# Feed-forward hidden-unit pipeline with bursty issue: merged in-place h1 ring, uneven unit slots, and a re-timed attention plan

A Trainium2 kernel in raw Bass, reviewed for correctness before it was run.

## The reference

~~~python
import numpy as np
import jax
import jax.numpy as jnp
def _softmax(x, axis=-1):
    return jax.nn.softmax(x, axis=axis)
def _gelu(x):
    return jax.nn.gelu(x, approximate=True)
def _silu(x):
    return jax.nn.silu(x)
def _sigmoid(x):
    return jax.nn.sigmoid(x)
def _layernorm(x, axis=-1, eps=1e-05):
    m = jnp.mean(x, axis=axis, keepdims=True)
    v = jnp.var(x, axis=axis, keepdims=True)
    return (x - m) / jnp.sqrt(v + eps)
def _scatter_add(tgt, idx, src, axis=0):
    return tgt.at[idx].add(src)
def _segment_sum(src, seg, n):
    return jax.ops.segment_sum(src, seg, n)
kernel_name = 'mk_metaformer_d1_conv_nhwc512_r4_25d84a'
def setup_inputs(seed: int=0):
    np.random.seed(seed)
    _w = jnp.asarray
    def _rec_inputs():
        import jax
        import jax.numpy as jnp
        _gk = jax.random.key(seed)
        x = -0.0001538 + 1 * jax.random.normal(jax.random.fold_in(_gk, 1), (16, 16, 48, 128), jnp.float32)
        return x
    x = _rec_inputs()
    def _L0_conv_setup():
        import jax, jax.numpy as jnp
        import numpy as np
        import math
        H = 8
        MAX_POS = 48
        MAX_PART = 16
        def _rel_bias(table, L, max_len):
            b = table[max_len - L:max_len + L - 1]
            idx = jnp.arange(L)
            rel = idx[None, :] - idx[:, None] + (L - 1)
            return jnp.transpose(b[rel], (2, 0, 1))
        key = jax.random.key(seed)
        ks = jax.random.split(key, 7)
        B, N, T, C = (16, 16, 48, 128)
        s = 0.02
        return {'x': jax.random.normal(ks[0], (B, N, T, C), jnp.float32), 'Wq': jax.random.normal(ks[1], (C, C), jnp.float32) * s, 'Wk': jax.random.normal(ks[2], (C, C), jnp.float32) * s, 'Wv': jax.random.normal(ks[3], (C, C), jnp.float32) * s, 'Wo': jax.random.normal(ks[4], (C, C), jnp.float32) * s, 'rel_pos_bias': jax.random.normal(ks[5], (2 * MAX_POS - 1, H), jnp.float32) * s, 'particle_rel_pos_bias': jax.random.normal(ks[6], (2 * MAX_PART - 1, H), jnp.float32) * s}
    _L0_conv_all = _L0_conv_setup()
    _L0_conv_in = {k: v for k, v in _L0_conv_all.items() if k in ('Wq', 'Wk', 'Wv', 'Wo', 'rel_pos_bias', 'particle_rel_pos_bias')}
    del _L0_conv_all
    def _L0_ffn_setup():
        import jax, jax.numpy as jnp
        import numpy as np
        K = 2
        key = jax.random.key(seed)
        ks = jax.random.split(key, 6)
        B, T, d, E, dff = (2, 512, 128, 8, 512)
        x = jax.random.normal(ks[0], (B, T, d), dtype=jnp.float32)
        Wg = jax.random.normal(ks[1], (d, E), dtype=jnp.float32) * 0.02
        W1 = jax.random.normal(ks[2], (E, d, dff), dtype=jnp.float32) * 0.02
        b1 = jnp.zeros((E, dff), dtype=jnp.float32)
        W2 = jax.random.normal(ks[3], (E, dff, d), dtype=jnp.float32) * 0.02
        b2 = jnp.zeros((E, d), dtype=jnp.float32)
        return {'x': x, 'Wg': Wg, 'W1': W1, 'b1': b1, 'W2': W2, 'b2': b2}
    _L0_ffn_all = _L0_ffn_setup()
    _L0_ffn_in = {k: v for k, v in _L0_ffn_all.items() if k in ('Wg', 'W1', 'b1', 'W2', 'b2')}
    del _L0_ffn_all
    return {'x': x, 'L0_conv_Wq': _L0_conv_in['Wq'], 'L0_conv_Wk': _L0_conv_in['Wk'], 'L0_conv_Wv': _L0_conv_in['Wv'], 'L0_conv_Wo': _L0_conv_in['Wo'], 'L0_conv_rel_pos_bias': _L0_conv_in['rel_pos_bias'], 'L0_conv_particle_rel_pos_bias': _L0_conv_in['particle_rel_pos_bias'], 'L0_ffn_Wg': _L0_ffn_in['Wg'], 'L0_ffn_W1': _L0_ffn_in['W1'], 'L0_ffn_b1': _L0_ffn_in['b1'], 'L0_ffn_W2': _L0_ffn_in['W2'], 'L0_ffn_b2': _L0_ffn_in['b2']}
def reference(x, L0_conv_Wq, L0_conv_Wk, L0_conv_Wv, L0_conv_Wo, L0_conv_rel_pos_bias, L0_conv_particle_rel_pos_bias, L0_ffn_Wg, L0_ffn_W1, L0_ffn_b1, L0_ffn_W2, L0_ffn_b2):
    import jax
    import jax.numpy as jnp
    def _L0_conv_ref(x, Wq, Wk, Wv, Wo, rel_pos_bias, particle_rel_pos_bias):
        import jax, jax.numpy as jnp
        import numpy as np
        import math
        H = 8
        MAX_POS = 48
        MAX_PART = 16
        def _rel_bias(table, L, max_len):
            b = table[max_len - L:max_len + L - 1]
            idx = jnp.arange(L)
            rel = idx[None, :] - idx[:, None] + (L - 1)
            return jnp.transpose(b[rel], (2, 0, 1))
        B, N, T, C = x.shape
        hd = C // H
        L = N * T
        xf = x.reshape(B, L, C)
        q = (xf @ Wq).reshape(B, L, H, hd).transpose(0, 2, 1, 3)
        k = (xf @ Wk).reshape(B, L, H, hd).transpose(0, 2, 1, 3)
        v = (xf @ Wv).reshape(B, L, H, hd).transpose(0, 2, 1, 3)
        att = jnp.einsum('bhqd,bhkd->bhqk', q, k) * (1.0 / math.sqrt(hd))
        att = att.reshape(B, H, N, T, N, T)
        bias_t = _rel_bias(rel_pos_bias, T, MAX_POS).reshape(1, H, 1, T, 1, T)
        bias_p = _rel_bias(particle_rel_pos_bias, N, MAX_PART).reshape(1, H, N, 1, N, 1)
        att = att + bias_t + bias_p
        causal = jnp.tril(jnp.ones((T, T), dtype=bool))
        att = jnp.where(causal[None, None, None, :, None, :], att, -jnp.inf)
        att = jax.nn.softmax(att.reshape(B, H, L, L), axis=-1)
        y = att @ v
        y = y.transpose(0, 2, 1, 3).reshape(B, L, C) @ Wo
        return y.reshape(B, N, T, C)
    def _L0_ffn_ref(x, Wg, W1, b1, W2, b2):
        import jax, jax.numpy as jnp
        import numpy as np
        K = 2
        logits = jnp.einsum('btd,de->bte', x, Wg)
        probs = jax.nn.softmax(logits, axis=-1)
        top_p, _top_i = jax.lax.top_k(probs, K)
        top_p = top_p / jnp.sum(top_p, axis=-1, keepdims=True)
        b2_sum = jnp.sum(b2, axis=0)
        out = jnp.zeros_like(x)
        for i in range(K):
            w_in = x * top_p[..., i:i + 1]
            h = jax.nn.gelu(jnp.einsum('btd,edf->ebtf', w_in, W1) + b1[:, None, None, :], approximate=False)
            out = out + jnp.einsum('ebtf,efd->btd', h, W2) + b2_sum
        return out
    def _gn(v, G=32, eps=1e-05):
        B_, H_, W_, C_ = v.shape
        g = v.reshape(B_, H_, W_, G, C_ // G)
        m = jnp.mean(g, axis=(1, 2, 4), keepdims=True)
        s = jnp.var(g, axis=(1, 2, 4), keepdims=True)
        return ((g - m) / jnp.sqrt(s + eps)).reshape(v.shape)
    def _ln_c(v, eps=1e-06):
        m = jnp.mean(v, axis=-1, keepdims=True)
        s = jnp.var(v, axis=-1, keepdims=True)
        return (v - m) / jnp.sqrt(s + eps)
    def _ln_t(v, eps=1e-05):
        m = jnp.mean(v, axis=-1, keepdims=True)
        s = jnp.var(v, axis=-1, keepdims=True)
        return (v - m) / jnp.sqrt(s + eps)
    def _to_tokens(v):
        B_, H_, W_, C_ = v.shape
        return v.reshape(B_, H_ * W_, C_)
    def _from_tokens(t, like):
        return t.reshape(like.shape)
    x = x + _L0_conv_ref(_ln_c(x), L0_conv_Wq, L0_conv_Wk, L0_conv_Wv, L0_conv_Wo, L0_conv_rel_pos_bias, L0_conv_particle_rel_pos_bias)
    t = _to_tokens(x)
    t = t + _L0_ffn_ref(_ln_t(t), L0_ffn_Wg, L0_ffn_W1, L0_ffn_b1, L0_ffn_W2, L0_ffn_b2)
    x = _from_tokens(t, x)
    return x
_drawn_inputs = setup_inputs
def setup_inputs(seed=0):
    import zlib
    import numpy as np
    out = dict(_drawn_inputs(seed))
    spreads = {'L0_ffn_b1': (0.0, 0.1), 'L0_ffn_b2': (0.0, 0.1)}
    factors = {'L0_conv_Wq': 8.0,
     'L0_conv_Wk': 8.0,
     'L0_conv_Wv': 8.0,
     'L0_conv_Wo': 8.0,
     'L0_conv_rel_pos_bias': 8.0,
     'L0_conv_particle_rel_pos_bias': 8.0,
     'L0_ffn_Wg': 8.0}
    for name, (base, spread) in spreads.items():
        noise = np.random.default_rng([zlib.crc32(name.encode()), seed]).standard_normal(out[name].shape)
        drawn = base * np.exp(spread * noise) if base else spread * noise
        out[name] = jnp.asarray(drawn.astype(out[name].dtype))
    for name, factor in factors.items():
        out[name] = (out[name] * factor).astype(out[name].dtype)
    return out
~~~

## The kernel before

This version passed the check below.

Parts that the change does not touch are left out, as marked.

~~~python
from contextlib import ExitStack
import concourse.bass as bass
from concourse import mybir
F32 = mybir.dt.float32
F32R = mybir.dt.float32r
BF16 = mybir.dt.bfloat16
I32 = mybir.dt.int32
ALU = mybir.AluOpType
ACT = mybir.ActivationFunctionType
AX = mybir.AxisListType
P = 128
BATCHES, PARTS, TIMES, C = 16, 16, 48, 128
HEADS, HD = 8, 16
TOK = PARTS * TIMES
TPT = P // PARTS
TILES = TOK // P
GH = 4
GROUPS = HEADS // GH
EXPERTS, DFF = 8, 512
FT = DFF // P
UNITS_PER_CHUNK = EXPERTS * FT
CHUNKS = 2
CT = TOK // CHUNKS
HT = TILES // CHUNKS
UNITS = CHUNKS * UNITS_PER_CHUNK
LAG = 4
NHS = 4
QCOLS = 512
ZW = 2688
NEG = -1e30
STACK_DMAS = 6
HALF = TOK // 2
QW = TOK + HALF
TIME_ROWS = (48, 79, 111)
PART_ROWS = (64, 96)
PART_N = PARTS - 1
MAX_ROW = 127
PAD = 2 * P
LN_EPS = (1e-6, 1e-5)
RSQRT_SEED = 1597463007.0
NEWTON = 3
Z_AT = {(0, 0): 0, (1, 0): 512, (2, 0): 896, (4, 1): 1152, (3, 0): 1408, (5, 1): 1536,
        (3, 1): 1664, (2, 1): 1920, (1, 1): 2176, (0, 1): 2432}
def attention_plan():
    def maxima(g, slots):
        return [(slot, "maxima", (g, n // 3, n % 3)) for n, slot in enumerate(slots)]
    plan = [(-5, "stats", 0), (-5, "seed", 0), (-4, "root", (0, 0)), (-4, "root", (0, 1)), (-4, "root", (0, 2)),
            (-3, "scale", (0, 0)), (-2, "scale", (0, 1)), (0, "turn", 0), (2, "query", 0), (2, "key", 0), (4, "value", 0)]
    plan += [(4, "stack", (0, hh)) for hh in range(GH)]
    plan += maxima(0, (8, 9, 10, 11, 12, 13, 14, 15, 16, 17, 18, 20)) + [(22, "rows", 0)]
    for hh in range(GH):
        plan += [(26, "scores", (0, hh, n)) for n in range(3)] + [(26, "stack", (1, hh))]
    plan += [(27, "mix", (0, 0)), (28, "mix", (0, 1))]
    late = [(30, "sums", 0), (32, "divide", 0)] + maxima(1, (31, 31, 32, 33, 34, 36, 36, 37, 38, 39, 39, 40))
    plan += sorted(late, key=lambda step: step[0]) + [(41, "rows", 1)]
    plan += [(44, "scores", (1, n // 3, n % 3)) for n in range(12)]
    plan += [(44, "mix", (1, 0)), (45, "mix", (1, 1)), (46, "sums", 1), (47, "divide", 1), (49, "project", 0), (50, "load", 1)]
    plan += [(50, "stats", 1), (51, "seed", 1), (51, "root", (1, 0)), (52, "root", (1, 1)), (52, "root", (1, 2)),
             (54, "scale", (1, 0)), (54, "scale", (1, 1)), (56, "turn", 1), (57, "gate", 0), (58, "weigh", 0),
             (60, "split", 0), (60, "split", 1)]
    return plan
PLAN = attention_plan()
WIDE_STEPS = ("turn", "query", "key", "value", "maxima", "rows", "scores", "sums", "divide", "project", "split")
NARROW_STEPS = ("mix", "gate")
WIDE = {(s, a): n for n, (s, a) in enumerate([(s, a) for _, s, a in PLAN if s in WIDE_STEPS])}
NARROW = {(s, a): n for n, (s, a) in enumerate([(s, a) for _, s, a in PLAN if s in NARROW_STEPS])}
assert len(WIDE) % 2 == 0
WPB = len(WIDE) // 2
NPB = len(NARROW)
VCHAIN = 2 * (5 + 3 * NEWTON) + 2
NH1 = 4
class Round:
    def __init__(self, eng, b):
        self.eng, self.b, self.base = eng, b, {}
    def at(self, per, n):
        if isinstance(self.b, int):
            return per * self.b + n
        if per not in self.base:
            self.base[per] = self.eng.snap(self.b * per)
        return self.base[per] + n
def window(ap, offset, dims):
    return bass.AP(ap.tensor, ap.offset + offset, [list(ap.ap[0])] + [list(d) for d in dims])
def build(nc, x, Wq, Wk, Wv, Wo, time_bias, part_bias, Wg, W1, b1, W2, b2, out):
    with ExitStack() as ctx:
        def sb(name, shape, dt=F32):
            return ctx.enter_context(nc.sbuf_tensor(name, shape, dt))
        def ps(name, shape):
            return ctx.enter_context(nc.psum_tensor(name, shape, F32))
        def sem(name):
            return ctx.enter_context(nc.semaphore(name))
        w1_hi = sb("w1_hi", [P, EXPERTS, DFF], F32R)
        w1_lo = sb("w1_lo", [P, EXPERTS, DFF], F32R)
        w2 = sb("w2", [P, EXPERTS * FT, C])
        b1_col = sb("b1_col", [P, EXPERTS * FT])
        b2_row = sb("b2_row", [P, C])
        wqkv = sb("wqkv", [P, 3, C])
# ... lines 97 to 107 left out
        val = sb("val", [P, TILES, HEADS, 2 * HD])
        stack = sb("stack", [P, HEADS * QW + GH * TOK], F32R)
        qst = stack[:, 0:HEADS * QW].rearrange("p (h t) -> p h t", h=HEADS)
        kst = stack[:, HEADS * QW:].rearrange("p (h t) -> p h t", h=GH)
        z = sb("z", [P, GH, ZW])
        maxes = sb("maxes", [P, GH * TILES])
        recip = sb("recip", [P, TILES, GH])
        max_rows = sb("max_rows", [GH * TILES, P])
        stats = act_t[:, 0:TILES * 6].rearrange("p (i s) -> p i s", s=6)
        moments = sb("moments", [P, TILES, 2])
        ln_v = sb("ln_v", [P, TILES])
        ln_i = sb("ln_i", [P, TILES], I32)
        ln_y = sb("ln_y", [P, TILES])
        ln_t = sb("ln_t", [P, TILES])
        sorted_l = halves[:, 3, QCOLS:QCOLS + 48].rearrange("p (i e) -> p i e", e=EXPERTS)
        gate_d = sb("gate_d", [P, TILES])
        gate_t = sb("gate_t", [P, TILES])
        gate_r = sb("gate_r", [P, TILES])
        top = sb("top", [P, TILES, 2])
        ratio = sb("ratio", [P, TILES, 2])
        x0_hi = sb("x0_hi", [P, TOK], F32R)
        x0_lo = sb("x0_lo", [P, TOK], F32R)
        ratio_b = sb("ratio_b", [P, TOK])
        res = sb("res", [P, TILES, C])
        h0 = sb("h0", [P, 2, CT])
        h1 = sb("h1", [P, NH1, CT])
        hsum = sb("hsum", [P, NHS, CT])
        outt = sb("outt", [P, HT, C])
        wide = [ps("wide0", [P, 1024]), ps("wide1", [P, 1024])]
        zps = [ps("zps0", [P, 512]), ps("zps1", [P, 512])]
        acc = ps("acc", [P, 512])
        narrow = ps("narrow", [P, 512])
        z_flat = z[:, :, :].rearrange("p g c -> p (g c)")
        spread = z_flat[:, 0:HEADS * (PAD + TOK)].rearrange("p (h t) -> p h t", h=HEADS)
        hot_stage = z_flat[0:48, 8192:8192 + P]
        t_tab = z_flat[0:40, 8320:8320 + TIMES * HEADS]
        t_hl = z_flat[0:40, 8704:8704 + TIMES * HEADS]
        p_tab = z_flat[64:111, 9088:9088 + PARTS * HEADS]
        p_first = z_flat[64:111, 9216:9216 + PARTS * HEADS]
        p_diff = z_flat[64:111, 9344:9344 + PARTS * HEADS]
        p_hl = z_flat[64:111, 9472:9472 + PARTS * HEADS]
        w1_stage = w2[:, :, :].rearrange("p e d -> p (e d)").rearrange("p (e f) -> p e f", f=DFF)
        ones = z_flat[0:1, 9600:9600 + P]
        b2_stage = z_flat[0:8, 9728:9728 + C]
# ... lines 152 to 190 left out
        h0_ready = sem("h0_ready")
        h1_ready = sem("h1_ready")
        hsum_ready = sem("hsum_ready")
        hsum_used = sem("hsum_used")
        out_ready = sem("out_ready")
        out_stored = sem("out_stored")
        block = ctx.enter_context(nc.Block())
        def rounds(eng, attention, unit, after, last=(), prepare=None):
            first = Round(eng, 0)
            for _, step, a in PLAN:
                attention(first, step, a)
                if prepare:
                    prepare(first, step, a)
            for slot, step, a in PLAN:
                if slot < 0:
                    attention(Round(eng, 1), step, a)
            for m in range(LAG):
                unit(first, m)
            def slots(this, following, ahead):
                def steps(k, late):
                    for r, start in ((following, 0), (ahead, UNITS)):
                        for slot, step, a in PLAN if r else ():
                            if slot + start == k and (step in last) == late:
                                attention(r, step, a)
                for k in range(UNITS):
                    steps(k, False)
                    if k + LAG < UNITS:
                        unit(this, k + LAG)
                    elif following:
                        unit(following, k + LAG - UNITS)
                    after(this, k)
                    steps(k, True)
            with eng.Fori(0, BATCHES - 1) as f:
                slots(Round(eng, f), Round(eng, f + 1), Round(eng, f + 2))
            slots(Round(eng, BATCHES - 1), None, None)
        def wide_at(r, step, a):
            n = WIDE[step, a]
            return n % 2, r.at(WPB, n // 2), r.at(WPB, n // 2 + 1)
        def taken(r, step, a):
            n = WIDE[step, a]
            return wide_free[n % 2], r.at(WPB, n // 2 + 1)
        @block.sync
        def _(sp):
            def load_x(b):
                for tl in range(TPT):
# ... lines 236 to 241 left out
            for to in PART_ROWS:
                sp.dma_start(kst[to:to + PART_N, :, :].bitcast(F32).rearrange("p h (i t) -> p (h i) t", t=P),
                             window(hot_stage[32:32 + PART_N, :], 0, [[0, GH * TILES], [1, P]])).then_inc(hots_placed, 16)
            for n, row in enumerate(TIME_ROWS):
                for to in (row, row + TPT):
                    sp.dma_start(window(kst[to:to + TPT, :, :].bitcast(F32), n * P, [[HALF, 2 * GH], [1, P]]),
# ... lines 248 to 250 left out
            def prepare(r, step, a):
                if (step, a) == ("value", 0):
                    sp.wait_ge(times_spread, 1)
                    sp.wait_ge(parts_spread, GROUPS)
                    sp.wait_ge(pool_set, POOL_SET)
                    for n, to in enumerate(TIME_ROWS):
                        for half in range(2):
                            rows, src = slice(to + half * TPT, to + (half + 1) * TPT), spread[32 * half:32 * half + TPT]
                            at = PAD - n * P
                            sp.dma_start(qst[rows, :, 0:TOK].bitcast(F32), src[:, :, at:at + TOK]).then_inc(bias_placed, 16)
                            sp.dma_start(qst[rows, :, TOK:QW].bitcast(F32), src[:, :, at:at + HALF]).then_inc(bias_placed, 16)
                    for h in range(HEADS):
                        c = h % GH
# ... lines 264 to 267 left out
                elif (step, a) == ("mix", (1, 1)):
                    sp.wait_ge(w1_low, 2)
                    sp.dma_start(w2[:, :, :], W2.rearrange("e (t p) d -> p (e t) d", p=P)).then_inc(w2_loaded, 16)
            def attention(r, step, a):
                if step == "load":
                    following = (r.b + 1) % BATCHES if isinstance(r.b, int) else sp.snap((r.b + 1) & (BATCHES - 1))
                    sp.wait_ge(*taken(r, "project", 0))
                    sp.sem_inc(sp_met, 1)
                    load_x(following)
                elif step == "stack":
                    g, hh = a
                    h = g * GH + hh
                    if g == 0:
                        if hh == 0:
                            sp.wait_ge(*taken(r, "key", 0))
                    else:
                        n = WIDE["scores", (0, hh, 2)]
# ... lines 285 to 287 left out
                    for n, (q, k) in enumerate(((0, 2), (1, 2), (0, 3))):
                        to = slice(n * HD, (n + 1) * HD)
                        sp.dma_start(window(stack[to, :].bitcast(F32), to_q, [[to_k - to_q, 2], [1, TOK]]),
                                     window(halves[rows, q, :], 0, [[(k - q) * TOK, 2], [1, TOK]])).then_inc(stack_loaded[hh], 16)
                    for n, q in enumerate((0, 1, 0)):
                        sp.dma_start(qst[n * HD:(n + 1) * HD, h, TOK:QW].bitcast(F32),
                                     halves[rows, q, HALF:TOK]).then_inc(stack_loaded[hh], 16)
                elif step == "rows":
                    sp.wait_ge(*taken(r, "rows", a))
                    for hh in range(GH):
                        row = qst[MAX_ROW:MAX_ROW + 1, a * GH + hh, :].bitcast(F32).rearrange("p (i t) -> p i t", t=P)
# ... lines 299 to 301 left out
            def after(r, k):
                if k % UNITS_PER_CHUNK == UNITS_PER_CHUNK - 1:
                    c = k // UNITS_PER_CHUNK
                    sp.wait_ge(out_ready, r.at(CHUNKS, c + 1 + 1))
                    for tl in range(TPT):
                        dst = out[r.b].rearrange("n (i t) c -> t n i c", t=TPT)[tl]
                        sp.dma_start(dst[:, c * HT:(c + 1) * HT, :],
                                     outt[tl * PARTS:(tl + 1) * PARTS, :, :]).then_inc(out_stored, 16)
            sp.sem_inc(out_stored, 16)
            rounds(sp, attention, lambda r, m: None, after, prepare=prepare)
            sp.wait_ge(x_loaded, 16 * TPT * (BATCHES + 1))
            sp.wait_ge(out_stored, 16 * (TPT * CHUNKS * BATCHES + 1))
        @block.gpsimd
        def _(pool):
# ... lines 316 to 319 left out
            done = 0
            for buf, value in cleared:
                if done:
                    pool.wait_ge(pool_set, done)
                pool.memset(buf, value).then_inc(pool_set, 1)
                done += 1
            hots = [(ident[:, :], 0, [[-1, P]]), (pick[:, :], -HD, [[-32, GH]])]
            times, parts = [[-1, TPT], [0, PARTS]], [[0, TPT], [-1, PARTS]]
            hots += [(hot_stage[0:TPT, :], 0, times), (hot_stage[32:32 + PART_N, :], 1, parts)]
            for buf, base, pattern in hots:
                if len(pattern) == 2:
                    buf = buf.rearrange("p (a b) -> p a b", a=pattern[0][1])
                pool.wait_ge(pool_set, done)
                pool.affine_select(out=buf, in_=buf, compare_op=ALU.not_equal, fill=1.0, base=base,
                                   pattern=pattern, channel_multiplier=1).then_inc(pool_set, 1)
                done += 1
            assert done == POOL_SMALL
            pool.wait_ge(biases_loaded, 16 * BIAS_LOADS)
            for row in (0, 32):
                v = t_tab[row:row + TPT, :].rearrange("p (m h) -> p m h", h=HEADS)
                pool.affine_select(out=v, in_=v, compare_op=ALU.is_ge, fill=NEG, base=TIMES - 1,
                                   pattern=[[-1, TIMES], [0, HEADS]], channel_multiplier=-1).then_inc(tables_masked, 1)
            for buf, value in later:
                pool.wait_ge(pool_set, done)
                pool.memset(buf, value).then_inc(pool_set, 1)
                done += 1
            assert done == POOL_SET
            pool.sem_inc(hsum_ready, NH1)
            def unit(r, m):
                pool.wait_ge(h1_ready, r.at(UNITS, m + 1))
                pool.wait_ge(hsum_used, r.at(UNITS, m + 1))
                pool.tensor_tensor(hsum[:, m % NHS, :], h0[:, m % 2, :], h1[:, m % NH1, :],
                                   ALU.add).then_inc(hsum_ready, 1)
            def prepare(r, step, a):
                if (step, a) == ("value", 0):
                    for a in range(2):
                        pool.wait_ge(w1_high, a + 1)
                        part = slice(a * EXPERTS // 2, (a + 1) * EXPERTS // 2)
                        pool.tensor_tensor(w1_lo[:, part, :], w1_stage[:, part, :], w1_hi[:, part, :],
                                           ALU.subtract).then_inc(w1_low, 1)
            rounds(pool, lambda r, step, a: None, unit, lambda r, k: None, prepare=prepare)
        @block.scalar
        def _(act):
            times = bass.AP(time_bias.tensor, time_bias.offset, [[HEADS, TPT], [HEADS, TIMES], [1, HEADS]])
            parts = bass.AP(part_bias.tensor, part_bias.offset + HEADS, [[HEADS, PART_N], [HEADS, PARTS], [1, HEADS]])
            first_part = bass.AP(part_bias.tensor, part_bias.offset, [[0, PART_N], [HEADS, PARTS], [1, HEADS]])
            for row in (0, 32):
# ... lines 367 to 371 left out
            act.wait_ge(setup_filled, 1)
            act.copy(b1_col[:, :], narrow[:, 0:EXPERTS * FT]).then_inc(act_set, 1)
            act.wait_ge(setup_filled, 2)
            act.copy(b2_row[:, :], acc[:, 0:C]).then_inc(act_set, 1)
            act.sem_inc(h0_ready, 2)
            def attention(r, step, a):
                if step in WIDE_STEPS:
                    s, _, filled = wide_at(r, step, a)
                    w = wide[s]
                if step == "turn":
                    act.wait_ge(wide_filled[s], filled)
                    act.copy(act_t[:, :], w[:, 0:TOK]).then_inc(wide_free[s], 1)
                elif step in ("query", "key"):
                    n, scale = (0, HD ** -0.5) if step == "query" else (2, 1.0)
                    act.wait_ge(wide_filled[s], filled)
                    act.activation(halves[:, n, :].bitcast(F32R), w[:, 0:TOK], ACT.Copy, scale=scale).then_inc(high_ready, 1)
                elif step == "value":
                    act.wait_ge(wide_filled[s], filled)
                    act.copy(val[:, :, :, 0:HD], w[:, 0:TOK].rearrange("p (i h d) -> p i h d", h=HEADS, d=HD)
                             ).then_inc(wide_free[s], 1)
                elif step == "rows":
                    act.wait_ge(wide_filled[s], filled)
                    act.activation(max_rows[:, :].bitcast(F32R), w[0:GH * TILES, 0:P], ACT.Copy,
                                   scale=-1.0).then_inc(wide_free[s], 1)
                elif step == "scores":
                    g, hh, part = a
                    act.wait_ge(wide_filled[s], filled)
                    if not (g == 0 and isinstance(r.b, int) and r.b == 0) and hh == 0 and part == 0:
                        n = NARROW["mix", (1 - g, 1)]
                        act.wait_ge(narrow_filled, r.at(NPB, n + 1 - (NPB if g == 0 else 0)))
                    z0, z1 = ((0, 896), (896, 1664), (1664, ZW))[part]
                    act.activation(z[:, hh, z0:z1], w[:, 0:z1 - z0], ACT.Exp).then_inc(wide_free[s], 1)
                elif step == "mix":
                    g, qc = a
                    n = NARROW[step, a]
                    cols = QCOLS if qc == 0 else TOK - QCOLS
                    act.wait_ge(narrow_filled, r.at(NPB, n + 1))
                    if g == 1:
                        act.wait_ge(*taken(r, "divide", 0))
                    act.copy(mixed[:, qc * QCOLS:qc * QCOLS + cols], narrow[:, 0:cols]).then_inc(narrow_free, 1)
                elif step == "gate":
                    act.wait_ge(gate_shifted, r.at(1, 1))
                    act.activation(gate_t[:, :], gate_d[:, :], ACT.Tanh, scale=0.5).then_inc(gate_exped, 1)
                elif step == "split":
                    act.wait_ge(wide_filled[s], filled)
                    if not (isinstance(r.b, int) and r.b == 0):
                        act.wait_ge(z_filled, r.at(UNITS, (a + 1) * UNITS_PER_CHUNK - UNITS))
                        act.wait_ge(z1_ready, r.at(UNITS, (a + 1) * UNITS_PER_CHUNK - UNITS + 2))
                    act.copy(x0_hi[:, a * CT:(a + 1) * CT], w[:, 0:CT]).then_inc(split_high, 1)
                    act.copy(ratio_b[:, a * CT:(a + 1) * CT], w[:, 512:512 + CT]).then_inc(split_high, 1)
            def unit(r, m):
                j = m % UNITS_PER_CHUNK
                act.wait_ge(hsum_ready, r.at(UNITS, m - 1 + NH1))
                act.wait_ge(z1_ready, r.at(UNITS, m + 1 + 2))
                act.activation(h0[:, m % 2, :], zps[m % 2][:, 0:CT], ACT.Gelu, bias=b1_col[:, j:j + 1]).then_inc(h0_ready, 1)
                act.activation(h1[:, m % NH1, :], h1[:, m % NH1, :], ACT.Gelu, bias=b1_col[:, j:j + 1]).then_inc(h1_ready, 1)
            def prepare(r, step, a):
                if (step, a) == ("value", 0):
                    for a in range(2):
                        part = slice(a * EXPERTS // 2, (a + 1) * EXPERTS // 2)
                        act.wait_ge(w1_loaded, 16 * EXPERTS)
                        act.copy(w1_hi[:, part, :], w1_stage[:, part, :]).then_inc(w1_high, 1)
            act.wait_ge(pool_set, POOL_SMALL)
            act.wait_ge(tables_masked, 2)
            for row in (0, 32):
                act.copy(t_hl[row:row + TPT, :].bitcast(F32R), t_tab[row:row + TPT, :]).then_inc(tables_high, 1)
            act.wait_ge(parts_less, 2)
            for row in (0, 32):
                act.copy(p_hl[row:row + PART_N, :].bitcast(F32R), p_diff[row:row + PART_N, :]).then_inc(tables_high, 1)
            act.wait_ge(tables_low, 2)
            for g in range(GROUPS):
# ... lines 443 to 445 left out
            act.wait_ge(act_set, 2)
            rounds(act, attention, unit, lambda r, k: None, prepare=prepare)
        @block.vector
        def _(vec):
            def prepare(r, step, a):
                if (step, a) == ("scale", (0, 1)):
                    vec.tensor_copy(spread[0:40, :, PAD:PAD + TOK].rearrange("p h (t n) -> p h t n", n=PARTS),
                                    window(t_hl, (TIMES - 1) * HEADS, [[1, HEADS], [-HEADS, TIMES], [0, PARTS]])
                                    ).then_inc(times_spread, 1)
            vec.wait_ge(biases_loaded, 16 * BIAS_LOADS)
            for row in (0, 32):
                rows = slice(row, row + PART_N)
                vec.tensor_tensor(p_diff[rows, :], p_tab[rows, :], p_first[rows, :], ALU.subtract).then_inc(parts_less, 1)
            vec.wait_ge(tables_high, 2)
            vec.tensor_tensor(t_hl[32:32 + TPT, :].bitcast(F32R), t_tab[32:32 + TPT, :], t_hl[32:32 + TPT, :],
# ... lines 461 to 464 left out
            vec.wait_ge(tables_low, 2)
            vec.sem_inc(z1_ready, 2)
            vec.sem_inc(out_ready, 1)
            chain = [0]
            def attention(r, step, a):
# ... lines 470 to 478 left out
                if step == "stats":
# ... lines 480 to 482 left out
                    else:
                        vec.wait_ge(*taken(r, "project", 0))
                    for i in range(TILES):
                        ins = vec.bn_stats(stats[:, i, :], src[:, i, :])
# ... lines 487 to 530 left out
                elif step == "divide":
# ... lines 532 to 535 left out
                    vec.tensor_tensor(mixed_n[a][:, 0:TOK], mixed[:, :], w[:, 0:TOK], ALU.mult).then_inc(wide_free[s], 1)
                elif step == "project":
                    vec.wait_ge(wide_filled[s], filled)
                    vec.tensor_tensor(xs[:, :, :], w[:, 0:TOK].rearrange("p (i c) -> p i c", c=C),
                                      x_in[:, :, :], ALU.add).then_inc(wide_free[s], 1)
                elif step == "gate":
                    n = NARROW[step, a]
                    vec.wait_ge(narrow_filled, r.at(NPB, n + 1))
                    vec.sem_inc(vec_met, 1)
                    for i in range(TILES):
                        ins = vec.max(sorted_l[:, i, :], narrow[:, i * EXPERTS:(i + 1) * EXPERTS])
# ... lines 547 to 549 left out
                elif step == "weigh":
# ... lines 551 to 557 left out
                    ins.then_inc(xn_ready, 1)
                    assert chain[0] == VCHAIN
                elif step == "split":
                    vec.wait_ge(split_high, r.at(4, 2 * a + 2))
                    ins = vec.tensor_tensor(x0_lo[:, a * CT:(a + 1) * CT], w[:, 0:CT], x0_hi[:, a * CT:(a + 1) * CT],
                                            ALU.subtract)
                    ins.then_inc(wide_free[s], 1)
                    if not (isinstance(r.b, int) and r.b == 0) and a == 0:
                        vec.wait_ge(out_ready, r.at(CHUNKS, 1 - CHUNKS + 1))
                    if a == 0:
                        residual(r, 0)
                    elif isinstance(r.b, int) and r.b == 0:
                        residual(r, 1)
            def residual(r, c):
                ts = slice(c * HT, (c + 1) * HT)
                vec.tensor_tensor(res[:, ts, :], xs[:, ts, :], window(b2_row[:, :], 0, [[0, HT], [1, C]]),
                                  ALU.add).then_inc(res_ready, 1)
            def unit(r, m):
                c = m // UNITS_PER_CHUNK
                vec.wait_ge(z_filled, r.at(UNITS, m + 1))
                vec.wait_ge(hsum_ready, r.at(UNITS, m + 1))
                vec.tensor_tensor(h1[:, m % NH1, :], zps[m % 2][:, 0:CT], ratio_b[:, c * CT:(c + 1) * CT],
                                  ALU.mult).then_inc(z1_ready, 1)
            def after(r, k):
                if k % UNITS_PER_CHUNK == UNITS_PER_CHUNK - 1:
                    c = k // UNITS_PER_CHUNK
                    vec.wait_ge(hsum_used, r.at(UNITS, k + 1 + NHS))
                    vec.wait_ge(out_stored, r.at(16 * TPT * CHUNKS, 16 * (TPT * c + 1)))
                    vec.wait_ge(res_ready, r.at(CHUNKS, CHUNKS))
                    vec.tensor_tensor(outt[:, :, :], acc[:, 0:CT].rearrange("p (i c) -> p i c", c=C),
                                      res[:, c * HT:(c + 1) * HT, :], ALU.add).then_inc(out_ready, 1)
                    if c == 1 and not isinstance(r.b, int):
                        vec.wait_ge(out_ready, r.at(CHUNKS, CHUNKS + 1))
                        residual(r, 1)
            rounds(vec, attention, unit, after, last=("stats", "seed", "root", "scale"), prepare=prepare)
        @block.tensor
        def _(pe):
            pe.wait_ge(pool_set, POOL_SMALL)
            pe.wait_ge(rows_staged, 16 * 2)
            pe.transpose(narrow[:, 0:EXPERTS * FT], b1_stage, ident[0:32, 0:32]).then_inc(setup_filled, 1)
            pe.matmul(acc[:, 0:C], twos, b2_stage, start=True, stop=True).then_inc(setup_filled, 1)
            pe.wait_ge(weights_loaded, 16 * WEIGHT_DMAS)
            pe.wait_ge(act_set, 2)
            def prepare(r, step, a):
                if (step, a) == ("value", 0):
                    pe.wait_ge(pool_set, POOL_SET)
                    pe.wait_ge(hots_placed, 16 * HOT_DMAS)
                    pe.wait_ge(parts_spread, GROUPS)
                    pe.wait_ge(bias_placed, 16 * BIAS_DMAS)
                elif (step, a) == ("divide", 1):
                    pe.wait_ge(wo_loaded, 16 * HEADS)
                elif (step, a) == PLAN[-1][1:]:
                    pe.wait_ge(w1_low, 2)
                    pe.wait_ge(w2_loaded, 16)
            pe.sem_inc(hsum_used, NHS)
            def attention(r, step, a):
                if step in WIDE_STEPS:
                    s, free, _ = wide_at(r, step, a)
                    w = wide[s]
                    if not (isinstance(free, int) and free <= 0):
                        pe.wait_ge(wide_free[s], free)
                if step in NARROW_STEPS:
                    free = r.at(NPB, NARROW[step, a])
                    if not (isinstance(free, int) and free <= 0):
                        pe.wait_ge(narrow_free, free)
                if step == "turn":
                    pe.wait_ge(xn_ready, r.at(5, 2 * (a + 1)))
                    for i in range(TILES):
                        ins = pe.transpose(w[:, i * P:(i + 1) * P], xn[:, i, :], ident[:, :])
                    ins.then_inc(wide_filled[s], 1)
                elif step in ("query", "key"):
                    pe.wait_ge(*taken(r, "turn", 0))
                    n = 0 if step == "query" else 1
                    pe.matmul(w[:, 0:512], wqkv[:, n, :], act_t[:, 0:512], start=True, stop=True)
                    pe.matmul(w[:, 512:TOK], wqkv[:, n, :], act_t[:, 512:TOK], start=True,
                              stop=True).then_inc(wide_filled[s], 1)
                elif step == "value":
                    for i in range(TILES):
                        ins = pe.matmul(w[:, i * P:(i + 1) * P], act_t[:, i * P:(i + 1) * P], wqkv[:, 2, :],
                                        start=True, stop=True)
                    ins.then_inc(wide_filled[s], 1)
                elif step == "maxima":
                    g, hh, part = a
                    if part == 0:
# ... lines 642 to 648 left out
                    ins.then_inc(wide_filled[s], 1)
                elif step == "rows":
                    pe.wait_ge(*taken(r, "maxima", (a, GH - 1, 2)))
                    pe.transpose(w[0:GH * TILES, 0:P], maxes[:, :], ident[:, :]).then_inc(wide_filled[s], 1)
                elif step == "scores":
# ... lines 654 to 663 left out
                elif step == "mix":
# ... lines 665 to 668 left out
                    for n, (i, q0) in enumerate(tiles):
                        for hh in range(GH):
                            if n == 0 and qc == 0:
                                pe.wait_ge(*taken(r, "scores", (g, hh, 2)))
                            at = Z_AT[i, qc]
                            ins = pe.matmul(narrow[32 * hh:32 * hh + 32, q0:width], val[:, i, g * GH + hh, :],
                                            z[:, hh, at:at + width - q0], start=(n == 0), stop=(n == len(tiles) - 1))
                    ins.then_inc(narrow_filled, 1)
                elif step == "sums":
                    pe.wait_ge(narrow_free, r.at(NPB, NARROW["mix", (a, 1)] + 1))
                    for i in range(TILES):
                        ins = pe.matmul(w[:, i * GH:(i + 1) * GH], mixed[:, i * P:(i + 1) * P], pick[:, :], start=True, stop=True)
                    ins.then_inc(wide_filled[s], 1)
                elif step == "divide":
                    pe.wait_ge(*taken(r, "sums", a))
                    for i in range(TILES):
                        for hh in range(GH):
                            ins = pe.matmul(w[32 * hh:32 * hh + 32, i * P:(i + 1) * P], recip[:, i, hh:hh + 1].broadcast_to([P, 32]),
                                            ident[:, :], start=True, stop=True)
                    ins.then_inc(wide_filled[s], 1)
                elif step == "project":
                    pe.wait_ge(*taken(r, "divide", 1))
                    for i in range(TILES):
                        for g in range(GROUPS):
# ... lines 693 to 695 left out
                elif step == "gate":
                    pe.wait_ge(*taken(r, "turn", 1))
                    for i in range(TILES):
                        ins = pe.matmul(narrow[:, i * EXPERTS:(i + 1) * EXPERTS], act_t[:, i * P:(i + 1) * P], wg[:, :],
                                        start=True, stop=True)
                    ins.then_inc(narrow_filled, 1)
                elif step == "split":
                    pe.wait_ge(xn_ready, r.at(5, 5))
                    for n in range(HT):
# ... lines 705 to 708 left out
                    ins.then_inc(wide_filled[s], 1)
            def unit(r, m):
                c, j = divmod(m, UNITS_PER_CHUNK)
                e, t = divmod(j, FT)
                if j == 0:
                    pe.wait_ge(*taken(r, "split", c))
                pe.wait_ge(h0_ready, r.at(UNITS, m + 1))
                cols = slice(c * CT, (c + 1) * CT)
                zp = zps[m % 2][:, 0:CT]
                hi, lo = w1_hi[:, e, t * P:(t + 1) * P], w1_lo[:, e, t * P:(t + 1) * P]
                pe.matmul(zp, lo, x0_hi[:, cols], start=True, stop=False)
                pe.matmul(zp, hi, x0_lo[:, cols], start=False, stop=False)
                pe.matmul(zp, hi, x0_hi[:, cols], start=False, stop=True).then_inc(z_filled, 1)
            def after(r, k):
                c, j = divmod(k, UNITS_PER_CHUNK)
                pe.wait_ge(hsum_ready, r.at(UNITS, k + 1 + NH1))
                if j == 0:
                    pe.wait_ge(out_ready, r.at(CHUNKS, c + 1))
                for n in range(HT):
                    ins = pe.matmul(acc[:, n * P:(n + 1) * P], hsum[:, k % NHS, n * P:(n + 1) * P], w2[:, j, :],
                                    start=(j == 0 and n == 0), stop=(j == UNITS_PER_CHUNK - 1), skip_group_check=True)
                ins.then_inc(hsum_used, 1)
            rounds(pe, attention, unit, after, prepare=prepare)
WEIGHT_DMAS = 4
POOL_KEYS = 14
POOL_SMALL = 12
POOL_SET = 16
BIAS_LOADS = 6
BIAS_DMAS = 4 * len(TIME_ROWS)
HOT_DMAS = 3 + 2 * len(TIME_ROWS)
_INS = ["x", "L0_conv_Wq", "L0_conv_Wk", "L0_conv_Wv", "L0_conv_Wo", "L0_conv_rel_pos_bias",
        "L0_conv_particle_rel_pos_bias", "L0_ffn_Wg", "L0_ffn_W1", "L0_ffn_b1", "L0_ffn_W2", "L0_ffn_b2"]
def kernel(**inputs):
    import numpy as np
    import concourse.bacc as bacc
# ... lines 744 to 746 left out
    for name in _INS:
        a = np.ascontiguousarray(inputs[name])
        arrays[f"in_{name}"] = a
        args.append(nc.dram_tensor(f"in_{name}", a.shape, mybir.dt.from_np(a.dtype), kind="ExternalInput").ap())
    args.append(nc.dram_tensor("out_dram", (BATCHES, PARTS, TIMES, C), F32, kind="ExternalOutput").ap())
    build(nc, *args)
    r = run_bass_kernel_spmd(nc, [arrays], core_ids=[0])
    return r.results[0]["out_dram"]
~~~

## The change

The change groups each attention score phase into a burst of six slots in which no feed-forward unit is started, so that ScalarE can run the exponentials back to back. Twelve earlier slots start two units each, which builds the lead that the burst uses up. To hold the longer lead, `hsum` is dropped. The GpSimd sum is written in place into `h1`, a ring of ten places whose turn lengths (10, then 9 six times) add up to the 64 units of a round, so places stay compile-time constants. VectorE now reuses a place once TensorE has consumed its previous unit, tracked by `hsum_used` with a starting credit of `UNITS`.

~~~diff
--- before.py
+++ after.py
@@ -23,9 +23,12 @@
 CT = TOK // CHUNKS
 HT = TILES // CHUNKS
 UNITS = CHUNKS * UNITS_PER_CHUNK
 LAG = 4
-NHS = 4
+BURSTS = (20, 41)
+BURST = 6
+DOUBLE = (6, 8, 10, 12, 14, 16, 27, 29, 31, 33, 35, 37)
+RING = 10
 QCOLS = 512
 ZW = 2688
 NEG = -1e30
 STACK_DMAS = 6
@@ -43,22 +46,26 @@
         (3, 1): 1664, (2, 1): 1920, (1, 1): 2176, (0, 1): 2432}
 def attention_plan():
     def maxima(g, slots):
         return [(slot, "maxima", (g, n // 3, n % 3)) for n, slot in enumerate(slots)]
+    def scores(g, at):
+        return [(at + n // 2, "scores", (g, n // 3, n % 3)) for n in range(3 * GH)]
     plan = [(-5, "stats", 0), (-5, "seed", 0), (-4, "root", (0, 0)), (-4, "root", (0, 1)), (-4, "root", (0, 2)),
-            (-3, "scale", (0, 0)), (-2, "scale", (0, 1)), (0, "turn", 0), (2, "query", 0), (2, "key", 0), (4, "value", 0)]
-    plan += [(4, "stack", (0, hh)) for hh in range(GH)]
-    plan += maxima(0, (8, 9, 10, 11, 12, 13, 14, 15, 16, 17, 18, 20)) + [(22, "rows", 0)]
-    for hh in range(GH):
-        plan += [(26, "scores", (0, hh, n)) for n in range(3)] + [(26, "stack", (1, hh))]
+            (-3, "scale", (0, 0)), (-2, "scale", (0, 1)), (0, "turn", 0), (1, "query", 0), (2, "key", 0), (3, "value", 0)]
+    plan += [(3, "stack", (0, hh)) for hh in range(GH)]
+    plan += maxima(0, (6, 7, 8, 9, 10, 11, 12, 13, 14, 15, 16, 16)) + [(17, "rows", 0)]
+    for n, step in enumerate(scores(0, BURSTS[0])):
+        plan.append(step)
+        if n % 3 == 2:
+            plan.append((step[0], "stack", (1, n // 3)))
     plan += [(27, "mix", (0, 0)), (28, "mix", (0, 1))]
-    late = [(30, "sums", 0), (32, "divide", 0)] + maxima(1, (31, 31, 32, 33, 34, 36, 36, 37, 38, 39, 39, 40))
-    plan += sorted(late, key=lambda step: step[0]) + [(41, "rows", 1)]
-    plan += [(44, "scores", (1, n // 3, n % 3)) for n in range(12)]
-    plan += [(44, "mix", (1, 0)), (45, "mix", (1, 1)), (46, "sums", 1), (47, "divide", 1), (49, "project", 0), (50, "load", 1)]
-    plan += [(50, "stats", 1), (51, "seed", 1), (51, "root", (1, 0)), (52, "root", (1, 1)), (52, "root", (1, 2)),
+    late = [(30, "sums", 0), (32, "divide", 0)] + maxima(1, (28, 29, 29, 30, 31, 32, 33, 34, 34, 35, 36, 37))
+    plan += sorted(late, key=lambda step: step[0]) + [(38, "rows", 1)]
+    plan += scores(1, BURSTS[1])
+    plan += [(47, "mix", (1, 0)), (48, "mix", (1, 1)), (49, "sums", 1), (50, "divide", 1), (51, "project", 0), (51, "load", 1)]
+    plan += [(51, "stats", 1), (52, "seed", 1), (52, "root", (1, 0)), (53, "root", (1, 1)), (53, "root", (1, 2)),
              (54, "scale", (1, 0)), (54, "scale", (1, 1)), (56, "turn", 1), (57, "gate", 0), (58, "weigh", 0),
-             (60, "split", 0), (60, "split", 1)]
+             (60, "split", 0), (62, "split", 1)]
     return plan
 PLAN = attention_plan()
 WIDE_STEPS = ("turn", "query", "key", "value", "maxima", "rows", "scores", "sums", "divide", "project", "split")
 NARROW_STEPS = ("mix", "gate")
@@ -67,9 +74,18 @@
 assert len(WIDE) % 2 == 0
 WPB = len(WIDE) // 2
 NPB = len(NARROW)
 VCHAIN = 2 * (5 + 3 * NEWTON) + 2
-NH1 = 4
+NH0 = 4
+FIRSTS = [0 if any(b <= k < b + BURST for b in BURSTS) else 2 if k in DOUBLE else 1 for k in range(UNITS)]
+assert sum(FIRSTS) == UNITS
+def ring_places():
+    turns = next([RING] * n + [RING - 1] * ((UNITS - RING * n) // (RING - 1)) for n in range(UNITS)
+                 if (UNITS - RING * n) % (RING - 1) == 0)
+    return [n for turn in turns for n in range(turn)]
+PLACE = ring_places()
+assert len(PLACE) == UNITS
+BACK = [next(d for d in range(1, UNITS + 1) if PLACE[m - d] == PLACE[m]) for m in range(UNITS)]
 class Round:
     def __init__(self, eng, b):
         self.eng, self.b, self.base = eng, b, {}
     def at(self, per, n):
@@ -129,10 +145,9 @@
         x0_lo = sb("x0_lo", [P, TOK], F32R)
         ratio_b = sb("ratio_b", [P, TOK])
         res = sb("res", [P, TILES, C])
         h0 = sb("h0", [P, 2, CT])
-        h1 = sb("h1", [P, NH1, CT])
-        hsum = sb("hsum", [P, NHS, CT])
+        h1 = sb("h1", [P, RING, CT])
         outt = sb("outt", [P, HT, C])
         wide = [ps("wide0", [P, 1024]), ps("wide1", [P, 1024])]
         zps = [ps("zps0", [P, 512]), ps("zps1", [P, 512])]
         acc = ps("acc", [P, 512])
@@ -211,14 +226,17 @@
                     for r, start in ((following, 0), (ahead, UNITS)):
                         for slot, step, a in PLAN if r else ():
                             if slot + start == k and (step in last) == late:
                                 attention(r, step, a)
+                m = LAG
                 for k in range(UNITS):
                     steps(k, False)
-                    if k + LAG < UNITS:
-                        unit(this, k + LAG)
-                    elif following:
-                        unit(following, k + LAG - UNITS)
+                    for _ in range(FIRSTS[k]):
+                        if m < UNITS:
+                            unit(this, m)
+                        elif following:
+                            unit(following, m - UNITS)
+                        m += 1
                     after(this, k)
                     steps(k, True)
             with eng.Fori(0, BATCHES - 1) as f:
                 slots(Round(eng, f), Round(eng, f + 1), Round(eng, f + 2))
@@ -343,13 +361,12 @@
                 pool.wait_ge(pool_set, done)
                 pool.memset(buf, value).then_inc(pool_set, 1)
                 done += 1
             assert done == POOL_SET
-            pool.sem_inc(hsum_ready, NH1)
+            pool.sem_inc(hsum_ready, NH0)
             def unit(r, m):
                 pool.wait_ge(h1_ready, r.at(UNITS, m + 1))
-                pool.wait_ge(hsum_used, r.at(UNITS, m + 1))
-                pool.tensor_tensor(hsum[:, m % NHS, :], h0[:, m % 2, :], h1[:, m % NH1, :],
+                pool.tensor_tensor(h1[:, PLACE[m], :], h0[:, m % 2, :], h1[:, PLACE[m], :],
                                    ALU.add).then_inc(hsum_ready, 1)
             def prepare(r, step, a):
                 if (step, a) == ("value", 0):
                     for a in range(2):
@@ -420,12 +437,12 @@
                     act.copy(x0_hi[:, a * CT:(a + 1) * CT], w[:, 0:CT]).then_inc(split_high, 1)
                     act.copy(ratio_b[:, a * CT:(a + 1) * CT], w[:, 512:512 + CT]).then_inc(split_high, 1)
             def unit(r, m):
                 j = m % UNITS_PER_CHUNK
-                act.wait_ge(hsum_ready, r.at(UNITS, m - 1 + NH1))
+                act.wait_ge(hsum_ready, r.at(UNITS, m - 1 + NH0))
                 act.wait_ge(z1_ready, r.at(UNITS, m + 1 + 2))
                 act.activation(h0[:, m % 2, :], zps[m % 2][:, 0:CT], ACT.Gelu, bias=b1_col[:, j:j + 1]).then_inc(h0_ready, 1)
-                act.activation(h1[:, m % NH1, :], h1[:, m % NH1, :], ACT.Gelu, bias=b1_col[:, j:j + 1]).then_inc(h1_ready, 1)
+                act.activation(h1[:, PLACE[m], :], h1[:, PLACE[m], :], ACT.Gelu, bias=b1_col[:, j:j + 1]).then_inc(h1_ready, 1)
             def prepare(r, step, a):
                 if (step, a) == ("value", 0):
                     for a in range(2):
                         part = slice(a * EXPERTS // 2, (a + 1) * EXPERTS // 2)
@@ -574,15 +591,15 @@
                                   ALU.add).then_inc(res_ready, 1)
             def unit(r, m):
                 c = m // UNITS_PER_CHUNK
                 vec.wait_ge(z_filled, r.at(UNITS, m + 1))
-                vec.wait_ge(hsum_ready, r.at(UNITS, m + 1))
-                vec.tensor_tensor(h1[:, m % NH1, :], zps[m % 2][:, 0:CT], ratio_b[:, c * CT:(c + 1) * CT],
+                vec.wait_ge(hsum_used, r.at(UNITS, m + 1 - BACK[m] + UNITS))
+                vec.tensor_tensor(h1[:, PLACE[m], :], zps[m % 2][:, 0:CT], ratio_b[:, c * CT:(c + 1) * CT],
                                   ALU.mult).then_inc(z1_ready, 1)
             def after(r, k):
                 if k % UNITS_PER_CHUNK == UNITS_PER_CHUNK - 1:
                     c = k // UNITS_PER_CHUNK
-                    vec.wait_ge(hsum_used, r.at(UNITS, k + 1 + NHS))
+                    vec.wait_ge(hsum_used, r.at(UNITS, k + 1 + RING))
                     vec.wait_ge(out_stored, r.at(16 * TPT * CHUNKS, 16 * (TPT * c + 1)))
                     vec.wait_ge(res_ready, r.at(CHUNKS, CHUNKS))
                     vec.tensor_tensor(outt[:, :, :], acc[:, 0:CT].rearrange("p (i c) -> p i c", c=C),
                                       res[:, c * HT:(c + 1) * HT, :], ALU.add).then_inc(out_ready, 1)
@@ -608,9 +625,9 @@
                     pe.wait_ge(wo_loaded, 16 * HEADS)
                 elif (step, a) == PLAN[-1][1:]:
                     pe.wait_ge(w1_low, 2)
                     pe.wait_ge(w2_loaded, 16)
-            pe.sem_inc(hsum_used, NHS)
+            pe.sem_inc(hsum_used, UNITS)
             def attention(r, step, a):
                 if step in WIDE_STEPS:
                     s, free, _ = wide_at(r, step, a)
                     w = wide[s]
@@ -720,13 +737,13 @@
                 pe.matmul(zp, hi, x0_lo[:, cols], start=False, stop=False)
                 pe.matmul(zp, hi, x0_hi[:, cols], start=False, stop=True).then_inc(z_filled, 1)
             def after(r, k):
                 c, j = divmod(k, UNITS_PER_CHUNK)
-                pe.wait_ge(hsum_ready, r.at(UNITS, k + 1 + NH1))
+                pe.wait_ge(hsum_ready, r.at(UNITS, k + 1 + NH0))
                 if j == 0:
                     pe.wait_ge(out_ready, r.at(CHUNKS, c + 1))
                 for n in range(HT):
-                    ins = pe.matmul(acc[:, n * P:(n + 1) * P], hsum[:, k % NHS, n * P:(n + 1) * P], w2[:, j, :],
+                    ins = pe.matmul(acc[:, n * P:(n + 1) * P], h1[:, PLACE[k], n * P:(n + 1) * P], w2[:, j, :],
                                     start=(j == 0 and n == 0), stop=(j == UNITS_PER_CHUNK - 1), skip_group_check=True)
                 ins.then_inc(hsum_used, 1)
             rounds(pe, attention, unit, after, prepare=prepare)
 WEIGHT_DMAS = 4
~~~

## The check

The check is the build for the chip, then a run in the instruction-level simulator with its race detector on. The run must end, and the outputs must be finite and agree with the reference within bounds. The ways it can end:

A. it passes
B. a data race: two accesses to the same memory (SBUF, PSUM or DRAM) that nothing orders, a PSUM bank conflict among them
C. a semaphore race: a wait that different increments can meet, or an increment or clear that is not ordered with a wait and can change what the wait sees
D. deadlock or hang: instructions wait on each other for ever, whether the build finds the cycle, the simulator stops, or the run times out
E. NaN or inf turns up in an output or on the way
F. wrong values: finite, but they differ from the reference by more than the check allows
G. a read of memory that was never written or still holds another tile's data, or an access out of bounds
H. the build refuses the kernel: no space, an operand or instruction that the hardware rules do not allow, or a check of the builder such as low-precision accumulation
I. the chip stops the program with an error

## The review, before the run

**Schedule counts, safe.** `FIRSTS` has 12 zeros (slots 20–25 and 41–46), 12 twos and 40 ones, which sum to 64. The plan stays sorted by slot, so the `WIDE` order matches the emission order. There are 62 wide steps, an even number.

**Ring arithmetic, safe.** `ring_places()` picks n = 1, giving turns of 10 and six of 9. `BACK` is 9 for m = 0–8, 64 for m = 9, 10 for m = 10–18 and 9 afterwards. With 64 credits, `m + 1 - BACK[m] + UNITS` is met exactly when unit m − BACK[m] has been consumed. Unit 10 waits for 65, which is unit 0 consumed.

**Deadlock at full lead, closed.** The lead reaches 10 for units 26–29 and 47–50. Unit 29 in slot 19 needs unit 20, so TensorE must reach `after(20)`.
- Before that, TensorE issues two scores (wide 17 and 18). They need wide 15, freed by VectorE in slot 16, and wide 16, freed by ScalarE in slot 17. Both precede unit 29.
- Unit 26 needs `after(17)`. The `rows` step there needs only maxima from slot 16, which VectorE runs before its units.
- Slots 37–41 have the same shape, with wide 44 and 45 needing 42 and 43.

**h1 and h0, safe.** VectorE writes, ScalarE applies Gelu after `z1_ready`, GpSimd adds after `h1_ready`, and TensorE reads after `hsum_ready`. `h0[m % 2]` is rewritten only after the sum of unit m − 2 (`m - 1 + NH0`, with four credits). `zps` is still guarded by `h0_ready`.

**split(1) at slot 62, probably safe.** The next round's `scale (0,1)` is a late VectorE step in the same slot, so it follows VectorE's split. `scale (0,0)` at slot 61 must write only the first half of `xn`. Its body is left out.

**SBUF.** `h1` plus `hsum` held 8 rows of 1,536 bytes and now `h1` holds 10, which adds 3 KiB per partition. The kernel was already large, so a small risk of no space remains.

**acc, the least trusted place.** TensorE accumulates 32 units into `acc`, and VectorE then reads it into `outt`. The only guard against the last accumulation is `vec.wait_ge(hsum_used, r.at(UNITS, k + 1 + RING))`. The old form was `k + 1 + NHS`, and it was exact because TensorE began with `pe.sem_inc(hsum_used, NHS)`. The start is now `pe.sem_inc(hsum_used, UNITS)`, so the matching value is `k + 1 + UNITS`.
- In round 0 at k = 31 the wait asks for 31 + 1 + 10 = 42, and the semaphore starts at 64. The wait is already met. The needed value is 96.
- At k = 63 it asks for 74, which is met after ten units. The needed value is 128.

Nothing else supplies the order. `out_stored` comes from the output DMAs and `res_ready` from VectorE itself. In slot 31 VectorE's last unit is 38. Its `hsum_used` wait covers unit 29, and its `z_filled` wait covers everything TensorE issued before `unit(38)`, which includes `after(30)`. TensorE's `after(31)` comes after `unit(38)`, so its three matmuls into `acc` are unordered with VectorE's read of the same bank. The PSUM page of the Trainium skill calls simultaneous TensorE-write and VectorE-read on one bank and quadrant a collision.

In the last round no following units exist. VectorE's last unit is 63 in slot 59, so `after(59)` to `after(63)` are all unordered with the final read.

The premature `out_ready` then lets `after(32)` restart `acc`, but TensorE's own program order keeps that write behind `after(31)`. The unordered pair is the matmul write against the VectorE read. The race detector should report it; without the detector, `outt` could miss the last unit.

Chances: A 3%, B 85%, C 2%, D 3%, E 0.5%, F 3%, G 0.5%, H 2.5%, I 0.5%.

Forecast: B

## The result

The version failed with a data race.

~~~text
PsumBankConflict: PSUM bank conflict (core 0): DVE READ(acc) and the earlier PE WRITE(acc) both use PSUM bank 6, partitions 0-31, and nothing orders them: the earlier instruction is PE instruction #715 and engine DVE is only synchronized with PE instructions through #712. Two engines may not access one 2048-byte PSUM bank within the same 32-partition quadrant at the same time, reads included and whether or not their bytes overlap (here partitions 0-127 on PE and 0-127 on DVE): the bank is one single-ported RAM per partition and the hardware does not arbitrate. On trn2 the NEFF runs to completion and NRT reports TRAINIUM_NC_ERROR_TYPE_PSUM_COLLISION (NRT_EXEC_COMPLETED_WITH_ERR, code 1004), a colliding read can return corrupted data and a colliding Activation or DVE write is mostly dropped; measured for every pairing of a PE write, an Activation read or write and a DVE read or write in one block, clean across quadrants and across banks. Order the two with a semaphore wait, or put them on different banks. (neuron-cc's scheduler fences such pairs, in a pass concourse does not run; Tile serializes the accesses to each PSUM bank.)
Prior Instruction I-4237 :  PE Matmult out=[dt.float32@acc_set+256:[[512, 128], [1, 128]]] in=[dt.float32@w2_set+3968:[[4096, 128], [1, 128]], dt.float32@h1_set+1408:[[3840, 128], [1, 128]]] start_tensor_calc=False stop_tensor_calc=True tile_size=(128, 128) tile_position=(0, 0)  update:S[hsum_used]++1
Current Instruction I-2479 : DVE TensorTensor wait:S[res_ready]>=R[DVE_tmp_2476] out=[dt.float32@outt_set:[[384, 128], [1, 384]]] in=[dt.float32@acc_set:[[512, 128], [1, 384]], dt.float32@res_set:[[768, 128], [1, 384]]] op=AluOpType.add  update:S[out_ready]++1
~~~

## The repair

A later version passed the same check. Against the failing version:

~~~diff
--- before.py
+++ after.py
@@ -592,19 +592,19 @@
             def unit(r, m):
                 c = m // UNITS_PER_CHUNK
                 vec.wait_ge(z_filled, r.at(UNITS, m + 1))
                 vec.wait_ge(hsum_used, r.at(UNITS, m + 1 - BACK[m] + UNITS))
                 vec.tensor_tensor(h1[:, PLACE[m], :], zps[m % 2][:, 0:CT], ratio_b[:, c * CT:(c + 1) * CT],
                                   ALU.mult).then_inc(z1_ready, 1)
             def after(r, k):
                 if k % UNITS_PER_CHUNK == UNITS_PER_CHUNK - 1:
                     c = k // UNITS_PER_CHUNK
-                    vec.wait_ge(hsum_used, r.at(UNITS, k + 1 + RING))
+                    vec.wait_ge(hsum_used, r.at(UNITS, k + 1 + UNITS))
                     vec.wait_ge(out_stored, r.at(16 * TPT * CHUNKS, 16 * (TPT * c + 1)))
                     vec.wait_ge(res_ready, r.at(CHUNKS, CHUNKS))
                     vec.tensor_tensor(outt[:, :, :], acc[:, 0:CT].rearrange("p (i c) -> p i c", c=C),
                                       res[:, c * HT:(c + 1) * HT, :], ALU.add).then_inc(out_ready, 1)
                     if c == 1 and not isinstance(r.b, int):
                         vec.wait_ge(out_ready, r.at(CHUNKS, CHUNKS + 1))
                         residual(r, 1)
             rounds(vec, attention, unit, after, last=("stats", "seed", "root", "scale"), prepare=prepare)
         @block.tensor
~~~

## Why

The fault is one wait in VectorE's `after`: `vec.wait_ge(hsum_used, r.at(UNITS, k + 1 + RING))`. It is meant to hold VectorE's read of `acc` until TensorE has added the last hidden unit of the chunk. `hsum_used` rises by one per consumed unit, on top of a starting credit. The earlier version began with `pe.sem_inc(hsum_used, NHS)` and waited for `k + 1 + NHS`, which is exact. The change raised the credit to `UNITS`, but gave this wait `RING`, the depth of the buffer.

For k = 31 in round 0 the wait asks for 31 + 1 + 10 = 42, while the semaphore starts at 64. The value that means "unit 31 consumed" is 64 + 32 = 96. Each round adds 64 to both sides, so the wait stays 54 short in every round. It therefore orders nothing useful.

The tool's operands identify the pair:
- `w2_set+3968` is 31 × 128, so j = 31, and `stop_tensor_calc=True` agrees.
- `h1_set+1408` is 3 × 384 + 2 × 128, so ring place 3 and n = 2. `PLACE[31]` is (31 − 10) mod 9 = 3, whereas `PLACE[63]` is 8. The matmul is the third of `after(31)`, chunk 0.
- The VectorE wait uses a register, `R[DVE_tmp_2476]`, so the read is the one inside the `Fori` body. The last round uses plain integers.

The synchronisation distance fits too. Up to and including slot 31, `FIRSTS` sums to 32 − 6 + 9 = 35, so with `LAG` = 4 the last unit issued is 38. VectorE's `z_filled` wait for unit 38 covers TensorE through that unit's last matmul. TensorE then issues the HT = 3 matmuls of `after(31)`. The tool says VectorE is synchronized through #712 and the offender is #715, which is exactly three later. The match of #712 to unit 38 is an inference from this count.

The other waits before the read give no order with those matmuls. `out_stored` counts the stores, and `res_ready` is raised by VectorE itself.

The repair changes only this expression, to `k + 1 + UNITS`. Now 96 can be reached only by 64 credits plus 32 completed units. The increment sits on the last of the three matmuls, so the whole accumulation precedes the read. For k = 63 the wait becomes 128, which is exact in the same way. This is a cure, since it restores the data dependence and does not merely quiet the checker. It adds no cycle here: TensorE's `after(31)` needs the sum of unit 31, and VectorE's part in that lies before its own `after(31)`. The later version passed.

The schedule, `BURSTS`, `DOUBLE`, the in-place sum, `ring_places()` and the place-reuse wait `m + 1 - BACK[m] + UNITS` are not at fault. They stand unchanged in the passing version.

The evidence does not settle whether the outputs would have been wrong. It also does not show the same race at k = 63, which follows from the arithmetic but was not run.

## On a chip

It can do harm on a chip: the PSUM page of the Trainium skill says a TensorE write and a VectorE read that overlap on one bank and quadrant raise a collision error (status 1004), and that such reads mostly return wrong data. From the code, even without overlap VectorE could read `acc` before the last unit is added and store an incomplete sum. Whether a given run hits either depends on timing, which nothing shown measures.

## The review in hindsight

The review was right, in letter and in place. The deciding step was comparing the changed credit, `pe.sem_inc(hsum_used, UNITS)`, with every wait on that semaphore, and computing 42 against 64 where 96 was needed. It then looked for other order and found that VectorE's `z_filled` wait stops at `unit(38)`, with "TensorE's `after(31)`" issued after it. The tool's #712 and #715 fit that gap of three matmuls. It also set aside a second suspicion correctly: `after(32)` cannot restart `acc` early, because it follows `after(31)` in TensorE's own program order. The points it left open, SBUF space and the lines left out around `scale`, caused no failure in the repaired version, which passed.

## What to carry to other kernels

When a semaphore's starting credit changes, recompute every wait on that semaphore, not only the one the new buffer scheme needs. Where each thing adds one, a wait for "n things done" must ask for at least the credit plus n, whatever the depth of the ring. Test each such wait in round 0: if its value is already at or below the starting credit, it waits for none of the counted work. A value above the credit can still be too low, as 74 is for k = 63, where 128 is needed. If a semaphore both frees buffers and announces a finished accumulation, check the two uses separately.
